# A change to a kernel

A Trainium2 kernel in raw Bass for eight cores. Each change is traced through the code before it is run; then its result is given, and at the end why.

## The inputs

From the reference program:

~~~python
kernel_name = 'mk_recurrent_d1_jaxref_2048_9c1908'
def setup_inputs(seed: int = 0):
    np.random.seed(seed)
    _w = jnp.asarray
    def _L0_attn_setup():
        import jax, jax.numpy as jnp
        import numpy as np
        B, T, FEATS, HEAD = (2, 2048, 2048, 16)
        DIM_HEAD = FEATS // HEAD
        EPS = float(jnp.finfo(jnp.float32).eps)
        def _rms_norm(u, g):
            return u * jax.lax.rsqrt(jnp.mean(u * u, axis=-1, keepdims=True) + EPS) * g
        key = jax.random.key(seed)
        kx, kw = jax.random.split(key)
        x = jax.random.normal(kx, (B, T, FEATS), dtype=jnp.float32)
        W = jax.random.normal(kw, (FEATS, FEATS), dtype=jnp.float32) / np.sqrt(FEATS)
        g1 = jnp.ones((DIM_HEAD,), dtype=jnp.float32)
        g2 = jnp.ones((DIM_HEAD,), dtype=jnp.float32)
        g3 = jnp.ones((DIM_HEAD,), dtype=jnp.float32)
        return {'x': x, 'W': W, 'g1': g1, 'g2': g2, 'g3': g3}
    _L0_attn_in = _L0_attn_setup()
    def _L0_ffn_setup():
        import jax, jax.numpy as jnp
        import numpy as np
        HIDDEN = 2048
        INTER = 8192
        B, S = (4, 1024)
        def _qmatmul(x, w_int8, scale):
            y = jnp.einsum('bsh,ho->bso', x, w_int8.astype(x.dtype))
            return y * scale
        key = jax.random.key(seed)
        ks = jax.random.split(key, 7)
        x = jax.random.normal(ks[0], (B, S, HIDDEN), dtype=jnp.float32)
        w_gate = jax.random.randint(ks[1], (HIDDEN, INTER), -128, 128, dtype=jnp.int32).astype(jnp.int8)
        w_up = jax.random.randint(ks[2], (HIDDEN, INTER), -128, 128, dtype=jnp.int32).astype(jnp.int8)
        w_down = jax.random.randint(ks[3], (INTER, HIDDEN), -128, 128, dtype=jnp.int32).astype(jnp.int8)
        s_gate = jax.random.uniform(ks[4], (INTER,), dtype=jnp.float32) * 0.02 + 0.001
        s_up = jax.random.uniform(ks[5], (INTER,), dtype=jnp.float32) * 0.02 + 0.001
        s_down = jax.random.uniform(ks[6], (HIDDEN,), dtype=jnp.float32) * 0.02 + 0.001
        return {'x': x, 'w_gate': w_gate, 'w_up': w_up, 'w_down': w_down, 's_gate': s_gate, 's_up': s_up, 's_down': s_down}
    _L0_ffn_in = _L0_ffn_setup()
    _d = {
        "L0_attn_x": _L0_attn_in["x"],
        "L0_attn_W": _L0_attn_in["W"],
        "L0_attn_g1": _L0_attn_in["g1"],
        "L0_attn_g2": _L0_attn_in["g2"],
        "L0_attn_g3": _L0_attn_in["g3"],
        "L0_ffn_w_gate": _L0_ffn_in["w_gate"],
        "L0_ffn_w_up": _L0_ffn_in["w_up"],
        "L0_ffn_w_down": _L0_ffn_in["w_down"],
        "L0_ffn_s_gate": _L0_ffn_in["s_gate"],
        "L0_ffn_s_up": _L0_ffn_in["s_up"],
        "L0_ffn_s_down": _L0_ffn_in["s_down"],
    }
    _x0 = _d["L0_attn_x"]
    _d["L0_attn_x"] = jax.random.normal(jax.random.fold_in(jax.random.key(seed), 1), (4, 2048, 2048), dtype=_x0.dtype)
    del _x0
    return _d
~~~

## The kernel

This version passes the check below. Parts that the changes do not touch are left out, as marked.

~~~python
import numpy as np
import ml_dtypes
import concourse.bass as bass
import concourse.mybir as mybir
from concourse.bass_utils import run_bass_kernel_spmd
from contextlib import ExitStack
F32 = mybir.dt.float32
BF16 = mybir.dt.bfloat16
I8 = mybir.dt.int8
AF = mybir.ActivationFunctionType
AX = mybir.AxisListType
ALU = mybir.AluOpType
KB = 1024
NTB = 16
NH = 16
NT = 2048
NC = 2048
ITOT = 8192
SEMAPHORES = (
    "ident_in", "small_in", "consts_set", "gq_set",
    "x_in0", "x_in1", "x_in2", "x_in3", "x_in4", "xT_in0", "xT_in1",
    "first_in0", "first_in1", "first_gate", "first_up", "first_tanh", "first_gated", "first_fused",
    "ln_part", "ln_mean", "ln_set", "ln_rstd", "xn_set", "xn_turned", "xnT_set", "xnT_copied",
    "w_done", "w_sq", "w_red", "w_rs", "rn_set",
    "shift_max", "shift_set",
    "rnT_in0", "rnT_in1", "rnTq_set", "att_done", "exp_done",
    "cs_done", "cs_copied", "s_all", "rs_set", "sel_set", "f_high", "f_set", "f_turned", "frow_set", "f_spread", "fbc_set", "z_set", "y_done", "y_set",
    "early_gate", "early_up", "early_tanh", "early_gated", "early_fused",
    "s_done", "s_staged", "s_out0", "s_out1",
    "sd_in", "gu_done", "silu_set", "fuse_set",
    "dn_group", "dn_done", "dn_scaled", "dn_silu", "dn_gated", "dn_out",
)
def build():
    nc = bass.Bass("TRN2", target_bir_lowering=False)
    x_in = nc.dram_tensor("x_in", [NT, NC], F32, kind="ExternalInput")
    wt_in = nc.dram_tensor("wt_in", [NC, NC], F32, kind="ExternalInput")
    ws_in = nc.dram_tensor("ws_in", [NC, NC], F32, kind="ExternalInput")
    g1_in = nc.dram_tensor("g1_in", [128, 1], F32, kind="ExternalInput")
    g2_in = nc.dram_tensor("g2_in", [128, 1], F32, kind="ExternalInput")
    g3_in = nc.dram_tensor("g3_in", [128, 1], F32, kind="ExternalInput")
    wgu_in = nc.dram_tensor("wgu_in", [64, 128, 2, 16, 128], I8, kind="ExternalInput")
    wd_in = nc.dram_tensor("wd_in", [64, 128, 4, 512], I8, kind="ExternalInput")
    sg_in = nc.dram_tensor("sg_in", [128, 64], F32, kind="ExternalInput")
    su_in = nc.dram_tensor("su_in", [128, 64], F32, kind="ExternalInput")
    sd_in = nc.dram_tensor("sd_in", [1, NC], F32, kind="ExternalInput")
    id_in = nc.dram_tensor("id_in", [128, 128], BF16, kind="ExternalInput")
    out_hbm = nc.dram_tensor("out", [1024, NC], F32, kind="ExternalOutput")
    s_dram = nc.dram_tensor("s_dram", [1024, NC], BF16, kind="Internal")
    base = (nc.sbuf_base + 31) & ~31
    def sb(name, shape, dtype, off):
        return nc.alloc_sbuf_tensor_at(name, shape, dtype, offset=base + off)
    xnT_lo = sb("xnT_lo", [128, 16, 1024], BF16, 0)
    rn = sb("rn", [128, 16, 2048], BF16, 32 * KB)
    whT = sb("whT", [128, 16, 2048], BF16, 96 * KB)
    E = sb("E", [128, 24, 1024], BF16, 96 * KB)
    fuse_a = sb("fuse_a", [128, 4, 1024], BF16, 192 * KB)
    fuse_b = sb("fuse_b", [128, 2, 1024], BF16, 203 * KB)
    fuse_c = sb("fuse_c", [128, 2, 1024], BF16, 156 * KB)
    fuse_d = sb("fuse_d", [128, 56, 1024], BF16, 32 * KB)
    fuse_e = sb("fuse_e", [128, 1024], BF16, 150 * KB)
    wgu_first = [sb(f"wgu_first{i}", [128, 2, 16, 128], BF16, 80 * KB + i * 8 * KB)
                 for i in range(2)]
    wgu = [sb(f"wgu{i}", [128, 2, 16, 128], BF16, 160 * KB + i * 8 * KB) for i in range(4)]
    wdb = [sb(f"wdb{i}", [128, 4, 512], BF16, 160 * KB + i * 4 * KB) for i in range(8)]
    silu_t = [sb(f"silu_t{i}", [128, 512], F32, 144 * KB + 2 * KB * i) for i in range(2)]
    sd_bc = sb("sd_bc", [128, 2048], F32, 0)
# ... lines 67 to 69 left out
    dsl = [sb(f"dsl{i}", [128, 512], F32, 24 * KB + i * 2 * KB) for i in range(2)]
    outs_t = [sb(f"outs_t{i}", [128, 512], F32, o * KB) for i, o in enumerate((28, 30, 144, 146))]
    x_t = [sb(f"x_t{i}", [128, 2048], F32, o)
           for i, o in enumerate((160 * KB, 168 * KB, 192 * KB, 32 * KB))]
    xn_t = [sb(f"xn_t{i}", [128, 2048], BF16, 176 * KB + i * 4 * KB) for i in range(2)]
    xnT_t = [sb(f"xnT_t{i}", [128, 16, 128], BF16, 184 * KB + i * 4 * KB) for i in range(2)]
    rnT = [sb(f"rnT{i}", [128, 16, 128], BF16, 160 * KB + i * 4 * KB) for i in range(2)]
    rnTq = [sb(f"rnTq{i}", [128, 16, 128], BF16, 168 * KB + i * 4 * KB) for i in range(2)]
    f_bc = sb("f_bc", [128, 1024], F32, 144 * KB)
    sel = sb("sel", [16, 8, 128], BF16, 148 * KB)
    early_e = sb("early_e", [128, 512], F32, 152 * KB)
    early_g = sb("early_g", [128, 512], F32, 154 * KB)
    ws = [sb(f"ws{i}", [128, 2048], BF16, o * KB) for i, o in enumerate(
        (160, 164, 168, 172, 128, 132, 136, 140, 104))]
    w_sq = [sb(f"w_sq{i}", [128, 512], F32, 203 * KB + i * 2 * KB) for i in range(2)]
    s_stage = [sb(f"s_stage{i}", [128, 2048], BF16, 96 * KB + i * 4 * KB) for i in range(2)]
    sml = 200 * KB
    gv = sb("gv", [128, 4], F32, sml + 64)
    ln_part = [sb(f"ln_part{i}", [128, 4, 6], F32, sml + 640 + 128 * i) for i in range(2)]
    ln_mv = [sb(f"ln_mv{i}", [128, 2], F32, sml + 96 + 32 * i) for i in range(2)]
    ln_sb = [sb(f"ln_sb{i}", [128, 2], F32, sml + 160 + 448 * i) for i in range(2)]
    S1 = [sb(f"S1_{i}", [128, 16], F32, sml + 192 + 64 * i) for i in range(2)]
    S2 = [sb(f"S2_{i}", [128, 16], F32, sml + 320 + 64 * i) for i in range(2)]
    Sc = sb("Sc", [128, 16], F32, sml + 448)
    rS = [sb(f"rS{i}", [128, 16], F32, sml + o) for i, o in enumerate((512, 2880))]
    f_hl = sb("f_hl", [128, 16], BF16, sml + 2944)
    shift = sb("shift", [128, 2], F32, sml + 576)
    ones_c = sb("ones_c", [128, 1], BF16, sml)
    eps = sb("eps", [128, 2], F32, sml + 32)
    rmsS = [sb(f"rmsS{i}", [128, 4], F32, sml + 896 + 32 * i) for i in range(2)]
    rsv = [sb(f"rsv{i}", [128, 8], F32, sml + 960 + 32 * i) for i in range(2)]
    sgv = sb("sgv", [128, 64], F32, sml + 1024)
    suv = sb("suv", [128, 64], F32, sml + 1280)
    ident = sb("ident", [128, 128], BF16, sml + 1536)
    gr1 = sb("gr1", [128, 128], F32, sml + 1792)
    hsg = sb("hsg", [128, 16], F32, sml + 2816)
    hgu = sb("hgu", [128, 16], F32, sml + 2976)
    frow = sb("frow", [16, 128], BF16, sml + 1792)
    gr2 = sb("gr2", [128, 128], F32, sml + 2304)
    with ExitStack() as ctx:
        PS = ctx.enter_context(nc.psum_tensor("PS", [128, 4096], F32))
        sem = {n: ctx.enter_context(nc.semaphore(n)) for n in SEMAPHORES}
        x_ld = [sem["x_in0"], sem["x_in1"], sem["x_in2"], sem["x_in3"]]
        xT_ld = [sem["xT_in0"], sem["xT_in1"]]
        wt_ld = [ctx.enter_context(nc.semaphore(f"wt_in{i}")) for i in range(8)]
        ws_ld = [ctx.enter_context(nc.semaphore(f"ws_in{i}")) for i in range(16)]
        wgu_ld = [ctx.enter_context(nc.semaphore(f"wgu_in{i}")) for i in range(4)]
        wd_ld = [ctx.enter_context(nc.semaphore(f"wd_in{i}")) for i in range(8)]
        xr_ld = [ctx.enter_context(nc.semaphore(f"xr_in{i}")) for i in range(4)]
        sb_ld = [ctx.enter_context(nc.semaphore(f"sb_in{i}")) for i in range(4)]
        o_st = [ctx.enter_context(nc.semaphore(f"out_st{i}")) for i in range(4)]
# ... lines 121 to 123 left out
        UNITS = ([(tb, q) for q in range(4) for tb in range(4)]
                 + [(tb, q) for tb in range(4, 14) for q in range(4)]
                 + [(14, 0), (14, 1), (15, 0), (15, 1), (14, 2), (14, 3), (15, 2), (15, 3)])
        def unit_bank(i):
            return 512 * ((i + 2) % 6)
        def x_place(tb):
            return tb if tb < 4 else tb % 2
        def x_landed(tb):
            return 16 if tb < 4 else 16 * ((tb - 4) // 2 + 2)
        def last_unit(tb):
            return max(i for i, (tile, q) in enumerate(UNITS) if tile == tb)
        def turn_bank(tb, grp):
            return (2 + 4 * (tb == 1) + grp) % 8
        SLOTS = 24
        def row_block(row):
            return (row + 8) % 16
        def slot_of(s):
            if s < 16:
                return 8 + s // 2, 8 * (s % 2)
            return s - 16, 0
        def e_slot(h, row):
            return (16 * h + row) % 24
        EARLY = 20
        Y_SLOT = (8, 9, 10, 11, 12, 13, 14, 15, 16, 17, 19, 20, 22, 23)
        FILL = (1, 1, 3, 1, 3, 3, 3, 3, 2, 2, 2, 2, 1, 1, 1, 1, 1, 1, 0, 0, 0, 0, 0, 0)
        FILL_0 = (8,) * 2 + (4,) * 15 + (3, 2, 3, 3, 2, 3, 4)
        SUMS = {17: (0,), 18: (1, 2), 19: (3,), 20: (4,), 21: (5, 6), 22: (7,)}
        def unit_in(h):
            return h + 2
        def U(e):
            return (1, 3)[e] if e < 2 else e + 2
        LATE = EARLY + 2
        def wgu_place(blk):
            return 2 + blk % 2 if blk < 11 else blk % 4
        def wgu_loads(blk):
            return sum(wgu_place(b) == wgu_place(blk) for b in range(blk + 1))
        def fuse_at(blk):
            if blk < 4:
                return fuse_a[:, blk, :]
            if blk < 6:
                return fuse_b[:, blk - 4, :]
            if blk < 8:
                return fuse_c[:, blk - 6, :]
            if blk == 10:
                return fuse_e[:, :]
            return fuse_d[:, {8: 1, 9: 3, 11: 0, 12: 2}.get(blk, blk - 9), :]
        def early_bank(e):
            return 512 * {0: 6, 2: 6, 18: 0}.get(e, 4)
        def late_bank(u):
            return 1024 * ((u - LATE) % 4)
        def down_bank(rt):
            return 512 * ((rt + 4) % 8)
        WS_ORDER = tuple(range(1, 16)) + (0,)
        def ws_half(fc, half):
            if 1 <= fc < 7 or fc == 15:
                return rn[:, 2 * min(fc, 7) + half, 1024:2048]
            return ws[fc - 7 if fc else 8][:, 1024 * half:1024 * (half + 1)]
        @block.tensor
        def pe(t):
            t.wait_ge(sem["ident_in"], 16)
            def turn_xn(tb, grp):
                t.wait_ge(sem["xn_set"], tb + 1)
                if tb >= 2:
                    t.wait_ge(sem["xnT_set"], 4 * (tb - 2) + grp + 1)
                ofs = 512 * turn_bank(tb, grp)
                for kk in range(4):
                    k = grp * 4 + kk
                    mm = t.matmul(
                        PS[:, ofs + kk * 128:ofs + (kk + 1) * 128],
                        xn_t[tb % 2][:, 128 * k:128 * (k + 1)], ident[:, :],
                        start=True, stop=True)
                mm.then_inc(sem["xn_turned"], 1)
            def first_matmuls(b, up, half):
                ofs = 512 * ((6 + 2 * b + up) % 8) + 256 * half
                for k in range(16):
# ... lines 199 to 206 left out
                if half:
                    mm.then_inc(sem["first_up" if up else "first_gate"], 1)
            for tb in range(2):
                for grp in range(4):
# ... lines 211 to 223 left out
            for i, (tb, q) in enumerate(UNITS):
# ... lines 225 to 231 left out
                for k in range(16):
# ... lines 233 to 236 left out
                    mm = t.matmul(PS[:, pofs:pofs + 512], lhsT,
                                  whT[:, k, 512 * q:512 * (q + 1)],
                                  start=(k == 0), stop=(k == 15))
                mm.then_inc(sem["w_done"], 1)
            def y_matmul(h, m):
                row, n = divmod(m, 2)
                if n == 0:
                    t.wait_ge(sem["z_set"], 16 * h + row + 1)
                if m == 0:
                    t.wait_ge(sem["fbc_set"], h + 1)
                mm = t.matmul(PS[:, 3072 + 512 * n:3584 + 512 * n],
                              rn[:, h, 128 * row_block(row):128 * (row_block(row) + 1)],
                              E[:, e_slot(h, row), 512 * n:512 * (n + 1)],
                              start=(row == 0), stop=(row == 15))
                if m == 31:
                    mm.then_inc(sem["y_done"], 1)
            def early_matmul(e, m):
                blk, half = divmod(U(e), 2)
                up, k = divmod(m, 16)
                pofs = early_bank(e) + 512 * up
                if m == 0:
                    t.wait_ge(wgu_ld[wgu_place(blk)], 16 * wgu_loads(blk))
                    if e == 0:
                        t.wait_ge(sem["first_fused"], 2)
                    elif e == 1:
                        t.wait_ge(sem["rn_set"], 64)
                    elif e == 2:
                        t.wait_ge(sem["early_fused"], 1)
                    elif e <= 17:
                        t.wait_ge(sem["cs_copied"], e - 2)
                    elif e == 19:
                        t.wait_ge(sem["cs_copied"], NH)
                elif m == 16:
                    if 3 <= e <= 17:
                        t.wait_ge(sem["frow_set"], e - 2)
                    elif e == 19:
                        t.wait_ge(sem["frow_set"], NH)
                mm = t.matmul(PS[:, pofs:pofs + 512], wgu[wgu_place(blk)][:, up, k, :],
                              xnT_lo[:, k, 512 * half:512 * (half + 1)],
                              start=(k == 0), stop=(k == 15))
                if m == 15:
                    mm.then_inc(sem["early_gate"], 1)
                elif m == 31:
                    mm.then_inc(sem["early_up"], 1)
            def y_row(h, row):
                for n in range(2):
                    y_matmul(h, 2 * row + n)
            def turn_f(h):
                t.wait_ge(sem["f_set"], h + 1)
                t.wait_ge(sem["early_fused"], h + 3)
                t.matmul(PS[0:16, 2560:2688], f_hl[:, :], ident[:, :],
                         start=True, stop=True).then_inc(sem["f_turned"], 1)
            def spread_f(h):
                t.wait_ge(sem["frow_set"], h + 1)
                if h >= 1:
                    t.wait_ge(sem["y_set"], h)
                else:
                    t.wait_ge(sem["sel_set"], 1)
                for jb in range(8):
                    mm = t.matmul(PS[:, 3072 + 128 * jb:3072 + 128 * (jb + 1)], sel[:, jb, :],
                                  frow[:, :], start=True, stop=True)
                mm.then_inc(sem["f_spread"], 1)
            t.wait_ge(sem["consts_set"], 3)
            for h in range(NH):
                t.wait_ge(sem["rnTq_set"], h + 1)
                fill = 0
                for s in range(SLOTS):
                    if h == 0 and s < 2:
                        t.wait_ge(sem["rn_set"], 60 + 2 * s)
                    if SLOTS * h + s >= 2:
                        t.wait_ge(sem["exp_done"], SLOTS * h + s - 1)
                    rb, first = slot_of(s)
                    for n in range(2):
                        mm = t.matmul(
                            PS[:, 1024 * (s % 2) + 512 * n:1024 * (s % 2) + 512 * (n + 1)],
                            rnTq[h % 2][:, rb, :],
                            rnT[h % 2][:, first + 4 * n:first + 4 * (n + 1), :],
                            start=True, stop=True)
                    mm.then_inc(sem["att_done"], 1)
                    if h >= 1:
                        if h >= 2 and s < 2:
                            y_row(h - 2, 14 + s)
                        if s == 2:
                            turn_f(h - 1)
                        elif s == 3:
                            spread_f(h - 1)
# ... lines 323 to 325 left out
                        if s in Y_SLOT:
                            y_row(h - 1, Y_SLOT.index(s))
                    else:
                        for m in range(fill, fill + FILL_0[s]):
                            early_matmul(m // 32, m % 32)
                        fill += FILL_0[s]
                    if s == 17:
                        t.wait_ge(sem["early_gated"], unit_in(h) + 1 if h >= 1 else 2)
                    for jb in SUMS.get(s, ()):
                        for row in range(8):
                            mm = t.matmul(PS[:, 2048 + jb:2049 + jb],
                                          E[:, e_slot(h, row), 128 * jb:128 * (jb + 1)],
                                          ones_c[:, :], start=(row == 0), stop=(row == 7))
                        if jb == 7:
                            mm.then_inc(sem["cs_done"], 1)
            y_row(NH - 2, 14)
            y_row(NH - 2, 15)
            t.wait_ge(sem["exp_done"], SLOTS * NH - 1)
            for m in range(32):
                if m == 4:
                    turn_f(NH - 1)
                elif m == 12:
                    spread_f(NH - 1)
                early_matmul(18, m)
            for row in range(2):
                y_row(NH - 1, row)
            t.wait_ge(sem["exp_done"], SLOTS * NH)
            for m in range(32):
                early_matmul(19, m)
# ... lines 355 to 357 left out
            for tb, part in ([(0, WS_ORDER[:14]), (1, WS_ORDER[:14]), (0, WS_ORDER[14:]),
                              (1, WS_ORDER[14:])] + [(tb, WS_ORDER) for tb in range(2, 8)]):
                pofs = (tb % 2) * 2048
                if tb == 1:
                    t.wait_ge(sem["early_fused"], EARLY)
                    t.wait_ge(sem["y_set"], NH)
                elif tb >= 2:
                    t.wait_ge(sem["s_staged"], tb - 1)
                for fc in part:
                    if tb == 0:
                        if 2 <= fc <= 11:
                            y_row(NH - 1, 4 + fc)
                        t.wait_ge(ws_ld[fc], 32)
                    lhsT = rn[:, fc, 128 * tb:128 * (tb + 1)]
                    for n in range(4):
                        mm = t.matmul(
                            PS[:, pofs + 512 * n:pofs + 512 * (n + 1)],
                            lhsT, ws_half(fc, n // 2)[:, 512 * (n % 2):512 * (n % 2 + 1)],
                            start=(fc == 1), stop=(fc == 0))
                    if fc == 0:
                        mm.then_inc(sem["s_done"], 1)
            for u in range(LATE, 128):
                blk, half = divmod(u, 2)
                pg = late_bank(u)
                w = wgu[wgu_place(blk)]
                if half == 0:
                    t.wait_ge(wgu_ld[wgu_place(blk)], 16 * wgu_loads(blk))
                if u == LATE:
# ... lines 386 to 394 left out
                for k in range(16):
                    mm = t.matmul(PS[:, pg + 512:pg + 1024], w[:, 1, k, :],
                                  xnT_lo[:, k, 512 * half:512 * (half + 1)],
                                  start=(k == 0), stop=(k == 15))
                mm.then_inc(sem["gu_done"], 1)
            for oc in range(4):
                for q in range(12):
                    grp = 16 * oc + q
                    t.wait_ge(wd_ld[grp % 8], 16 * (grp // 8 + 1))
                    for rt in range(8):
# ... lines 405 to 413 left out
                        if rt == 7:
                            mm.then_inc(sem["dn_group"], 1)
                for rt in range(8):
                    for q in range(12, 16):
# ... lines 418 to 427 left out
                        if q == 15:
                            mm.then_inc(sem["dn_done"], 1)
                        elif rt == 7:
                            mm.then_inc(sem["dn_group"], 1)
        @block.vector
        def dve(v):
            def gains():
# ... lines 435 to 446 left out
                v.tensor_scalar(shift[:, 0:1], shift[:, 0:1], -(128.0 ** 0.5), 64.0,
                                ALU.mult, ALU.add).then_inc(sem["shift_set"], 1)
                v.wait_ge(sem["shift_set"], 1)
                v.tensor_scalar_min(shift[:, 1:2], shift[:, 0:1], 0.0).then_inc(sem["shift_set"], 1)
                v.tensor_scalar_mul(hsg[:, :], sgv[:, 0:16], 0.5).then_inc(sem["gq_set"], 1)
                v.wait_ge(sem["gq_set"], 3)
                v.tensor_mul(hgu[:, :], hsg[:, :], suv[:, 0:16]).then_inc(sem["gq_set"], 1)
            def stats(tb):
                for c in range(4):
# ... lines 456 to 468 left out
            def copy_xnT(tb, grp):
                ofs = 512 * turn_bank(tb, grp)
                v.wait_ge(sem["xn_turned"], 4 * tb + grp + 1)
                v.tensor_copy(xnT_lo[:, 4 * grp:4 * (grp + 1), 128 * tb:128 * (tb + 1)],
                              PS[:, ofs:ofs + 512]).then_inc(sem["xnT_set"], 1)
            def first_gate(b):
                ofs = 512 * ((6 + 2 * b) % 8)
                v.wait_ge(sem["first_tanh"], b + 1)
                if b:
                    v.wait_ge(sem["first_fused"], b)
                v.scalar_tensor_tensor(
                    w_sq[1][:, :], w_sq[0][:, :], 1.0, PS[:, ofs:ofs + 512],
                    ALU.add, ALU.mult).then_inc(sem["first_gated"], 1)
            def first_product(b):
                ofs = 512 * ((7 + 2 * b) % 8)
                v.wait_ge(sem["first_gated"], b + 1)
                v.wait_ge(sem["first_up"], b + 1)
                v.scalar_tensor_tensor(
                    fuse_at(b)[:, 0:512], PS[:, ofs:ofs + 512],
                    hgu[:, b:b + 1], w_sq[1][:, :],
                    ALU.mult, ALU.mult).then_inc(sem["first_fused"], 1)
            def sums(i):
                v.wait_ge(sem["w_sq"], i + 1)
                v.reduce_sum(rmsS[i % 2][:, :],
                             bass.AP(w_sq[i % 2], 0, [[512, 128], [128, 4], [1, 128]]),
                             axis=AX.X).then_inc(sem["w_red"], 1)
            def norm(i):
                tb, q = UNITS[i]
                v.wait_ge(sem["w_rs"], 2 * i + 2)
                v.tensor_tensor(
                    bass.AP(rn, 4 * q * 2048 + tb * 128, [[32768, 128], [2048, 4], [1, 128]]),
                    bass.AP(PS, unit_bank(i), [[4096, 128], [128, 4], [1, 128]]),
                    bass.AP(rsv[i % 2], 0, [[8, 128], [1, 4], [0, 128]]),
                    ALU.mult).then_inc(sem["rn_set"], 1)
# ... lines 503 to 513 left out
            for b in range(2):
                first_gate(b)
                first_product(b)
            def turned_and_scaled(h):
                v.wait_ge(rnT_ld[h % 2], 16 * (h // 2 + 1))
                v.tensor_scalar_mul(rnTq[h % 2][:, :, :], rnT[h % 2][:, :, :],
                                    gv[:, 2:3]).then_inc(sem["rnTq_set"], 1)
            def row_sums(h):
                v.wait_ge(sem["exp_done"], SLOTS * (h + 1))
                v.wait_ge(sem["cs_copied"], h + 1)
                v.tensor_add(Sc[:, :], S1[h % 2][:, :], S2[h % 2][:, :]).then_inc(sem["s_all"], 1)
                v.wait_ge(sem["s_all"], h + 1)
                v.reciprocal(rS[h % 2][:, :], Sc[:, :]).then_inc(sem["rs_set"], 1)
                v.wait_ge(sem["rs_set"], h + 1)
                if h >= 1:
                    v.wait_ge(sem["f_turned"], h)
                v.tensor_copy(f_hl[:, 0:8], rS[h % 2][:, 0:8]).then_inc(sem["f_high"], 1)
                v.wait_ge(sem["f_high"], h + 1)
                v.tensor_sub(f_hl[:, 8:16], rS[h % 2][:, 0:8],
                             f_hl[:, 0:8]).then_inc(sem["f_set"], 1)
            def rows_of_f(h):
                v.wait_ge(sem["f_turned"], h + 1)
                if h >= 1:
                    v.wait_ge(sem["f_spread"], h)
                v.tensor_copy(frow[:, :], PS[0:16, 2560:2688]).then_inc(sem["frow_set"], 1)
            def keep_f(h):
                v.wait_ge(sem["f_spread"], h + 1)
                if h >= 1:
                    v.wait_ge(sem["z_set"], 16 * h)
                v.tensor_copy(f_bc[:, :], PS[:, 3072:4096]).then_inc(sem["fbc_set"], 1)
            def scale_row(h, row):
                if row == 0:
                    v.wait_ge(sem["fbc_set"], h + 1)
                rb = row_block(row)
                v.scalar_tensor_tensor(
                    E[:, e_slot(h, row), :], f_bc[:, :], rS[h % 2][:, rb:rb + 1],
                    E[:, e_slot(h, row), :], ALU.add, ALU.mult).then_inc(sem["z_set"], 1)
            def result(h):
                v.wait_ge(sem["y_done"], h + 1)
                v.tensor_scalar_mul(rn[:, h, 0:1024], PS[:, 3072:4096],
                                    gv[:, 3:4]).then_inc(sem["y_set"], 1)
            def early_gate(e):
                pofs = early_bank(e)
                v.wait_ge(sem["early_tanh"], e + 1)
                if e >= 1:
                    v.wait_ge(sem["early_fused"], e)
                v.scalar_tensor_tensor(
                    early_g[:, :], early_e[:, :], 1.0, PS[:, pofs:pofs + 512],
                    ALU.add, ALU.mult).then_inc(sem["early_gated"], 1)
            def early_product(e):
                blk, half = divmod(U(e), 2)
                pofs = early_bank(e) + 512
                v.wait_ge(sem["early_gated"], e + 1)
                v.wait_ge(sem["early_up"], e + 1)
                v.scalar_tensor_tensor(
                    fuse_at(blk)[:, 512 * half:512 * (half + 1)], PS[:, pofs:pofs + 512],
                    hgu[:, blk:blk + 1], early_g[:, :],
                    ALU.mult, ALU.mult).then_inc(sem["early_fused"], 1)
# ... lines 572 to 580 left out
            v.tensor_tensor(sel[:, :, :], bass.AP(ident, 0, [[128, 16], [1, 8], [0, 128]]),
                            bass.AP(ident, 8, [[128, 16], [1, 8], [0, 128]]),
                            ALU.add).then_inc(sem["sel_set"], 1)
            for h in range(NH):
                if h >= 1:
# ... lines 586 to 595 left out
                else:
                    early_gate(0)
                    early_product(0)
                if h + 1 < NH:
                    if h >= 1:
                        v.wait_ge(sem["att_done"], SLOTS * h)
                    turned_and_scaled(h + 1)
                if h >= 1:
                    for row in range(10, 12):
                        scale_row(h - 1, row)
                    early_product(unit_in(h))
                    for row in range(12, 15):
                        scale_row(h - 1, row)
                else:
                    early_gate(1)
                    early_product(1)
                    early_gate(2)
                v.wait_ge(sem["cs_done"], h + 1)
                v.tensor_copy(S2[h % 2][:, 0:8], PS[:, 2048:2056]).then_inc(sem["cs_copied"], 1)
                if h >= 1:
                    scale_row(h - 1, 15)
                else:
                    early_product(2)
            row_sums(NH - 1)
            result(NH - 2)
            rows_of_f(NH - 1)
            keep_f(NH - 1)
            for row in range(2):
                scale_row(NH - 1, row)
            for e in (18, 19):
                early_gate(e)
                early_product(e)
                for row in range(6 * (e - 18) + 2, 6 * (e - 17) + 2):
                    scale_row(NH - 1, row)
            for row in range(14, 16):
                scale_row(NH - 1, row)
            result(NH - 1)
            for tb in range(8):
                v.wait_ge(sem["s_done"], tb + 1)
                if tb >= 2:
                    v.wait_ge(s_st[tb % 2], 16 * (tb // 2))
                v.tensor_copy(s_stage[tb % 2][:, :],
                              PS[:, (tb % 2) * 2048:(tb % 2) * 2048 + 2048]).then_inc(sem["s_staged"], 1)
            for u in range(LATE, 128):
                blk, half = divmod(u, 2)
                pu = late_bank(u) + 512
                v.wait_ge(sem["gu_done"], u - LATE + 1)
                v.wait_ge(sem["silu_set"], u - LATE + 1)
                if u == 82:
                    v.wait_ge(s_st[0], 64)
                    v.wait_ge(s_st[1], 64)
                v.scalar_tensor_tensor(
                    fuse_at(blk)[:, 512 * half:512 * (half + 1)], PS[:, pu:pu + 512],
                    suv[:, blk:blk + 1], silu_t[u % 2][:, :],
                    ALU.mult, ALU.mult).then_inc(sem["fuse_set"], 1)
            v.wait_ge(sem["sd_in"], 16)
            def span(i):
                return (0, 512) if i < 31 else (256 * (i - 31), 256 * (i - 30))
            def scale_bank(i):
                oc, rt = divmod(min(i, 31), 8)
                a, b = span(i)
                v.wait_ge(sem["dn_done"], min(i, 31) + 1)
                if i >= 2:
                    v.wait_ge(sem["dn_out"], i - 1)
                v.tensor_tensor(dsc[i % 2][:, a:b], PS[:, down_bank(rt) + a:down_bank(rt) + b],
                                sd_bc[:, 512 * oc + a:512 * oc + b],
                                ALU.mult).then_inc(sem["dn_scaled"], 1)
            def gate_and_add(i):
# ... lines 664 to 673 left out
                v.tensor_tensor(outs_t[t4][:, a:b], dsc[i % 2][:, a:b], xr_t[t4][:, a:b],
                                ALU.add).then_inc(sem["dn_out"], 1)
            scale_bank(0)
            for i in range(33):
# ... lines 678 to 685 left out
        def act(s):
# ... lines 687 to 714 left out
            def root(i):
                s.wait_ge(sem["w_red"], i + 1)
                if i >= 2:
                    s.wait_ge(sem["rn_set"], i - 1)
                s.activation(rsv[i % 2][:, 0:4], rmsS[i % 2][:, :], AF.Ln, bias=eps[:, 1:2],
                             scale=1.0).then_inc(sem["w_rs"], 1)
                s.wait_ge(sem["w_rs"], 2 * i + 1)
                s.activation(rsv[i % 2][:, 0:4], rsv[i % 2][:, 0:4], AF.Exp, bias=0.0,
                             scale=-0.5).then_inc(sem["w_rs"], 1)
            def copy_xnT(tb, grp):
                ofs = 512 * turn_bank(tb, grp)
                s.wait_ge(sem["xn_turned"], 4 * tb + grp + 1)
                s.copy(xnT_lo[:, 4 * grp:4 * (grp + 1), 128 * tb:128 * (tb + 1)],
                       PS[:, ofs:ofs + 512]).then_inc(sem["xnT_copied"], 1)
# ... lines 729 to 744 left out
            for i in range(64):
# ... lines 746 to 753 left out
                if i >= 1:
                    root(i - 1)
                if i % 4 == 1 and 9 <= i < 57:
                    normalize((i - 9) // 4 + 4)
            s.wait_ge(sem["shift_set"], 2)
            def early_tanh(e):
                blk, pofs = U(e) // 2, early_bank(e)
                s.wait_ge(sem["early_gate"], e + 1)
                if e >= 1:
                    s.wait_ge(sem["early_gated"], e)
                s.activation(early_e[:, :], PS[:, pofs:pofs + 512], AF.Tanh, bias=0.0,
                             scale=hsg[:, blk:blk + 1]).then_inc(sem["early_tanh"], 1)
            for h in range(NH):
                for sl in range(SLOTS):
                    rb, first = slot_of(sl)
                    scores = PS[:, 1024 * (sl % 2):1024 * (sl % 2 + 1)]
                    s.wait_ge(sem["att_done"], SLOTS * h + sl + 1)
                    if first:
                        dst, total = scores, S2[h % 2][:, rb:rb + 1]
                    else:
                        dst, total = E[:, e_slot(h, (rb + 8) % 16), :], S1[h % 2][:, rb:rb + 1]
                    s.activation(dst, scores, AF.Exp, bias=shift[:, 1:2], scale=1.0,
                                 accum_out=total).then_inc(sem["exp_done"], 1)
                    if h == 0 and sl == 0:
                        root(63)
                    if h == 0 and sl in (2, 10, 18):
                        early_tanh(sl // 8)
                    elif h >= 1 and sl == 7:
                        early_tanh(unit_in(h))
            for e in range(18, EARLY):
# ... lines 784 to 800 left out
        def sp_queue(y):
            def load_x(tb):
                y.dma_start(out=x_t[x_place(tb)][:, :],
                            in_=x_in[128 * tb:128 * (tb + 1), :]).then_inc(x_ld[x_place(tb)], 16)
# ... lines 805 to 824 left out
            def turn(h):
                y.dma_start_transpose(
                    out=rnT[h % 2][:, :, :], in_=rn[:, h, :]).then_inc(rnT_ld[h % 2], 16)
            turn(0)
            for h in range(1, NH):
# ... lines 830 to 841 left out
            def load_x_and_s(i):
                oc, rt = divmod(i, 8)
                y.dma_start(out=xr_t[i % 4][:, :],
                            in_=x_in[128 * rt:128 * (rt + 1),
                                     512 * oc:512 * (oc + 1)]).then_inc(xr_ld[i % 4], 16)
                y.dma_start(out=s_sb[i % 4][:, :],
                            in_=s_dram[128 * rt:128 * (rt + 1),
                                       512 * oc:512 * (oc + 1)]).then_inc(sb_ld[i % 4], 16)
# ... lines 850 to 859 left out
            for i in range(4):
                y.wait_ge(o_st[i], 128 if i < 3 else 144)
        @block.gpsimd
        def pool(g):
            g.memset(eps[:, 0:1], 1e-5).then_inc(sem["consts_set"], 1)
            g.memset(eps[:, 1:2], 1.1920928955078125e-07).then_inc(sem["consts_set"], 1)
            g.memset(ones_c[:, :], 1.0).then_inc(sem["consts_set"], 1)
            g.wait_ge(x_ld[1], 16)
            for b in range(2):
# ... lines 869 to 879 left out
            def load_wgu(blk):
                if blk >= 2:
                    g.wait_ge(wgu_ld[wgu_place(blk)], 16 * (wgu_loads(blk) - 1))
                g.dma_start(out=wgu[wgu_place(blk)][:, :, :, :],
                            in_=wgu_in[blk, :, :, :, :]).then_inc(wgu_ld[wgu_place(blk)], 16)
            def load_ws(fc):
                for half in range(2):
                    g.dma_start(out=ws_half(fc, half),
                                in_=ws_in[128 * fc:128 * (fc + 1),
                                          1024 * half:1024 * (half + 1)]).then_inc(ws_ld[fc], 16)
            g.wait_ge(xT_ld[1], 96)
            load_wgu(0)
            g.wait_ge(sem["att_done"], 1)
            load_wgu(1)
            g.wait_ge(sem["early_up"], 1)
            load_wgu(2)
            for i in range(7):
                g.wait_ge(sem["early_up"], 2 * i + 2)
                load_wgu(i + 3)
                g.wait_ge(sem["y_set"], 2 * i + 2)
                if i >= 1:
                    load_ws(i)
            g.wait_ge(sem["early_up"], 16)
            load_wgu(10)
            g.wait_ge(sem["att_done"], SLOTS * (NH - 1))
            load_ws(7)
            load_ws(9)
            g.wait_ge(sem["early_up"], 18)
            load_wgu(11)
            g.wait_ge(sem["att_done"], SLOTS * NH)
            load_ws(8)
            load_ws(10)
            g.wait_ge(sem["y_done"], NH - 1)
            for fc in range(11, 15):
                load_ws(fc)
            g.wait_ge(sem["y_done"], NH)
            load_ws(15)
            load_ws(0)
            g.wait_ge(sem["s_done"], 8)
            for blk in range(12, 64):
                if blk >= 15:
                    g.wait_ge(sem["gu_done"], 2 * (blk - 14))
                load_wgu(blk)
            for grp in range(64):
                if grp < 8:
                    g.wait_ge(sem["gu_done"], 2 * (50 + grp // 2))
                else:
                    seen = grp - 7
                    g.wait_ge(sem["dn_group"], seen - seen // 16)
# ... lines 929 to 934 left out
_NC_CACHE = {}
def _get_nc():
    if "nc" not in _NC_CACHE:
        _NC_CACHE["nc"] = build()
    return _NC_CACHE["nc"]
def kernel(L0_attn_x, L0_attn_W, L0_attn_g1, L0_attn_g2, L0_attn_g3,
# ... lines 941 to 943 left out
    W = np.ascontiguousarray(np.asarray(L0_attn_W, dtype=np.float32))
# ... lines 945 to 982 left out
~~~

## The check

Each version is built for the chip and then run in the instruction-level simulator with its race detector on. The run must end, and the outputs must be finite and agree with the reference within bounds. A version can fail by a data race, a semaphore race, a deadlock, NaN or inf, wrong values, a read of memory that it has not written, or a refusal by the build. The simulator fills memory that was never written with NaN and refuses most reads of bytes that still belong to an earlier tile.

## Change 1, to the kernel above

~~~diff
--- before.py
+++ after.py
@@ -24,7 +24,7 @@
     "w_done", "w_sq", "w_red", "w_rs", "rn_set",
     "shift_max", "shift_set",
     "rnT_in0", "rnT_in1", "rnTq_set", "att_done", "exp_done",
-    "cs_done", "cs_copied", "s_all", "rs_set", "sel_set", "f_high", "f_set", "f_turned", "frow_set", "f_spread", "fbc_set", "z_set", "y_done", "y_set",
+    "cs_done", "cs_kept", "cs_copied", "s_all", "rs_set", "sel_set", "f_high", "f_set", "f_turned", "frow_set", "f_spread", "fbc_set", "z_set", "y_done", "y_set",
     "early_gate", "early_up", "early_tanh", "early_gated", "early_fused",
     "s_done", "s_staged", "s_out0", "s_out1",
     "sd_in", "gu_done", "silu_set", "fuse_set",
@@ -54,7 +54,8 @@
     whT = sb("whT", [128, 16, 2048], BF16, 96 * KB)
     E = sb("E", [128, 24, 1024], BF16, 96 * KB)
     fuse_a = sb("fuse_a", [128, 4, 1024], BF16, 192 * KB)
-    fuse_b = sb("fuse_b", [128, 2, 1024], BF16, 203 * KB)
+    fuse_b = sb("fuse_b", [128, 2, 1024], BF16, 202 * KB + 896)
+    XS = sb("XS", [128, 2560], BF16, 202 * KB + 896)
     fuse_c = sb("fuse_c", [128, 2, 1024], BF16, 156 * KB)
     fuse_d = sb("fuse_d", [128, 56, 1024], BF16, 32 * KB)
     fuse_e = sb("fuse_e", [128, 1024], BF16, 150 * KB)
@@ -92,7 +93,7 @@
     S2 = [sb(f"S2_{i}", [128, 16], F32, sml + 320 + 64 * i) for i in range(2)]
     Sc = sb("Sc", [128, 16], F32, sml + 448)
     rS = [sb(f"rS{i}", [128, 16], F32, sml + o) for i, o in enumerate((512, 2880))]
-    f_hl = sb("f_hl", [128, 16], BF16, sml + 2944)
+    f_hl = sb("f_hl", [128, 16], BF16, sml + 2304)
     shift = sb("shift", [128, 2], F32, sml + 576)
     ones_c = sb("ones_c", [128, 1], BF16, sml)
     eps = sb("eps", [128, 2], F32, sml + 32)
@@ -103,7 +104,7 @@
     ident = sb("ident", [128, 128], BF16, sml + 1536)
     gr1 = sb("gr1", [128, 128], F32, sml + 1792)
     hsg = sb("hsg", [128, 16], F32, sml + 2816)
-    hgu = sb("hgu", [128, 16], F32, sml + 2976)
+    hgu = sb("hgu", [128, 16], F32, sml + 2560)
     frow = sb("frow", [16, 128], BF16, sml + 1792)
     gr2 = sb("gr2", [128, 128], F32, sml + 2304)
     with ExitStack() as ctx:
@@ -141,13 +142,18 @@
             if s < 16:
                 return 8 + s // 2, 8 * (s % 2)
             return s - 16, 0
+        def column_blocks(s):
+            rb, first = slot_of(s)
+            if not first:
+                return (0, 4)
+            return (12, 8) if rb < 12 else (12,)
         def e_slot(h, row):
             return (16 * h + row) % 24
         EARLY = 20
         Y_SLOT = (8, 9, 10, 11, 12, 13, 14, 15, 16, 17, 19, 20, 22, 23)
         FILL = (1, 1, 3, 1, 3, 3, 3, 3, 2, 2, 2, 2, 1, 1, 1, 1, 1, 1, 0, 0, 0, 0, 0, 0)
         FILL_0 = (8,) * 2 + (4,) * 15 + (3, 2, 3, 3, 2, 3, 4)
-        SUMS = {17: (0,), 18: (1, 2), 19: (3,), 20: (4,), 21: (5, 6), 22: (7,)}
+        SUMS = {17: (8, 9, 10, 11), 18: (0, 1), 19: (2,), 20: (3, 4), 21: (5,), 22: (6, 7)}
         def unit_in(h):
             return h + 2
         def U(e):
@@ -161,21 +167,23 @@
             if blk < 4:
                 return fuse_a[:, blk, :]
             if blk < 6:
-                return fuse_b[:, blk - 4, :]
-            if blk < 8:
-                return fuse_c[:, blk - 6, :]
+                return fuse_c[:, blk - 4, :]
             if blk == 10:
                 return fuse_e[:, :]
-            return fuse_d[:, {8: 1, 9: 3, 11: 0, 12: 2}.get(blk, blk - 9), :]
+            if blk == 63:
+                return fuse_b[:, 0, :]
+            return fuse_d[:, {6: 5, 7: 7, 8: 1, 9: 3, 11: 0, 12: 2, 13: 4, 14: 6}.get(blk, blk - 7), :]
         def early_bank(e):
             return 512 * {0: 6, 2: 6, 18: 0}.get(e, 4)
         def late_bank(u):
             return 1024 * ((u - LATE) % 4)
         def down_bank(rt):
             return 512 * ((rt + 4) % 8)
-        WS_ORDER = tuple(range(1, 16)) + (0,)
+        WS_ORDER = tuple(range(2, 15)) + (1, 15, 0)
         def ws_half(fc, half):
-            if 1 <= fc < 7 or fc == 15:
+            if fc == 1:
+                return fuse_b[:, half, :]
+            if 2 <= fc < 7 or fc == 15:
                 return rn[:, 2 * min(fc, 7) + half, 1024:2048]
             return ws[fc - 7 if fc else 8][:, 1024 * half:1024 * (half + 1)]
         @block.tensor
@@ -263,8 +271,10 @@
                     elif e == 2:
                         t.wait_ge(sem["early_fused"], 1)
                     elif e <= 17:
+                        t.wait_ge(sem["cs_kept"], e - 2)
                         t.wait_ge(sem["cs_copied"], e - 2)
                     elif e == 19:
+                        t.wait_ge(sem["cs_kept"], NH)
                         t.wait_ge(sem["cs_copied"], NH)
                 elif m == 16:
                     if 3 <= e <= 17:
@@ -305,12 +315,11 @@
                         t.wait_ge(sem["rn_set"], 60 + 2 * s)
                     if SLOTS * h + s >= 2:
                         t.wait_ge(sem["exp_done"], SLOTS * h + s - 1)
-                    rb, first = slot_of(s)
-                    for n in range(2):
+                    rb = slot_of(s)[0]
+                    for n, cb in enumerate(column_blocks(s)):
                         mm = t.matmul(
                             PS[:, 1024 * (s % 2) + 512 * n:1024 * (s % 2) + 512 * (n + 1)],
-                            rnTq[h % 2][:, rb, :],
-                            rnT[h % 2][:, first + 4 * n:first + 4 * (n + 1), :],
+                            rnTq[h % 2][:, rb, :], rnT[h % 2][:, cb:cb + 4, :],
                             start=True, stop=True)
                     mm.then_inc(sem["att_done"], 1)
                     if h >= 1:
@@ -332,10 +341,15 @@
                     if s == 17:
                         t.wait_ge(sem["early_gated"], unit_in(h) + 1 if h >= 1 else 2)
                     for jb in SUMS.get(s, ()):
-                        for row in range(8):
-                            mm = t.matmul(PS[:, 2048 + jb:2049 + jb],
-                                          E[:, e_slot(h, row), 128 * jb:128 * (jb + 1)],
-                                          ones_c[:, :], start=(row == 0), stop=(row == 7))
+                        if jb < 8:
+                            parts = [E[:, e_slot(h, row), 128 * jb:128 * (jb + 1)]
+                                     for row in range(8)]
+                        else:
+                            parts = [XS[:, 512 * row + 128 * (jb - 8):512 * row + 128 * (jb - 7)]
+                                     for row in range(4)]
+                        for i, part in enumerate(parts):
+                            mm = t.matmul(PS[:, 2048 + jb:2049 + jb], part, ones_c[:, :],
+                                          start=(i == 0), stop=(i == len(parts) - 1))
                         if jb == 7:
                             mm.then_inc(sem["cs_done"], 1)
             y_row(NH - 2, 14)
@@ -373,7 +387,7 @@
                         mm = t.matmul(
                             PS[:, pofs + 512 * n:pofs + 512 * (n + 1)],
                             lhsT, ws_half(fc, n // 2)[:, 512 * (n % 2):512 * (n % 2 + 1)],
-                            start=(fc == 1), stop=(fc == 0))
+                            start=(fc == WS_ORDER[0]), stop=(fc == 0))
                     if fc == 0:
                         mm.then_inc(sem["s_done"], 1)
             for u in range(LATE, 128):
@@ -520,6 +534,7 @@
                                     gv[:, 2:3]).then_inc(sem["rnTq_set"], 1)
             def row_sums(h):
                 v.wait_ge(sem["exp_done"], SLOTS * (h + 1))
+                v.wait_ge(sem["cs_kept"], h + 1)
                 v.wait_ge(sem["cs_copied"], h + 1)
                 v.tensor_add(Sc[:, :], S1[h % 2][:, :], S2[h % 2][:, :]).then_inc(sem["s_all"], 1)
                 v.wait_ge(sem["s_all"], h + 1)
@@ -611,7 +626,9 @@
                     early_product(1)
                     early_gate(2)
                 v.wait_ge(sem["cs_done"], h + 1)
-                v.tensor_copy(S2[h % 2][:, 0:8], PS[:, 2048:2056]).then_inc(sem["cs_copied"], 1)
+                v.tensor_copy(S2[h % 2][:, 0:8], PS[:, 2048:2056]).then_inc(sem["cs_kept"], 1)
+                v.tensor_tensor(S2[h % 2][:, 12:16], PS[:, 2056:2060], S2[h % 2][:, 12:16],
+                                ALU.add).then_inc(sem["cs_copied"], 1)
                 if h >= 1:
                     scale_row(h - 1, 15)
                 else:
@@ -769,7 +786,14 @@
                     scores = PS[:, 1024 * (sl % 2):1024 * (sl % 2 + 1)]
                     s.wait_ge(sem["att_done"], SLOTS * h + sl + 1)
                     if first:
-                        dst, total = scores, S2[h % 2][:, rb:rb + 1]
+                        total = S2[h % 2][:, rb:rb + 1]
+                        if h >= 1 and sl == 1:
+                            s.wait_ge(sem["cs_done"], h)
+                        if rb < 12:
+                            dst = XS[:, 512 * (rb - 8):512 * (rb - 8) + 1024]
+                        else:
+                            scores = PS[:, 1024 * (sl % 2):1024 * (sl % 2) + 512]
+                            dst = scores
                     else:
                         dst, total = E[:, e_slot(h, (rb + 8) % 16), :], S1[h % 2][:, rb:rb + 1]
                     s.activation(dst, scores, AF.Exp, bias=shift[:, 1:2], scale=1.0,
@@ -897,7 +921,7 @@
                 g.wait_ge(sem["early_up"], 2 * i + 2)
                 load_wgu(i + 3)
                 g.wait_ge(sem["y_set"], 2 * i + 2)
-                if i >= 1:
+                if i >= 2:
                     load_ws(i)
             g.wait_ge(sem["early_up"], 16)
             load_wgu(10)
@@ -909,6 +933,8 @@
             g.wait_ge(sem["att_done"], SLOTS * NH)
             load_ws(8)
             load_ws(10)
+            g.wait_ge(sem["cs_done"], NH)
+            load_ws(1)
             g.wait_ge(sem["y_done"], NH - 1)
             for fc in range(11, 15):
                 load_ws(fc)
~~~

### Trace

**Step 1. The diff in order.**
- Semaphores: adds `cs_kept`.
- `fuse_b` moves from 203 KB to 202 KB + 896, and `XS` (2560 bf16, 5120 bytes) starts at the same place.
- `f_hl` moves to sml+2304 and `hgu` to sml+2560.
- `column_blocks` and `SUMS` change which score columns and column sums are made.
- `fuse_at`: blocks 4, 5 go to `fuse_c`, 63 to `fuse_b`, 6 and 7 to `fuse_d` slots 5 and 7, the rest to `blk - 7`.
- `WS_ORDER` and `ws_half`: fc 1 sits in `fuse_b` and is used fourteenth.
- PE: extra `cs_kept` waits, scores by `column_blocks`, sums from `XS`, start flag at `WS_ORDER[0]`.
- DVE: a wait in `row_sums`, and a second PSUM read adding into S2[12:16].
- ACT: exp writes to `XS`, with a wait on `cs_done`.
- Pool: `load_ws(1)` moves after `cs_done` = 16.

**Step 2. Space.** `XS` ends at 206848+896+5120 = 212864 bytes. The usable size is 208 KiB = 212992, so 128 bytes remain for `base`. The value of `nc.sbuf_base` is not printed; this stays a small open risk. Below it, `rS[1]` ends at sml+2944 = 202 KB + 896, exactly where `XS` begins.

**Step 3. Moved small buffers.** `gr2` covers sml+2304 to 2816, so `f_hl` (2304..2336) and `hgu` (2560..2624) lie inside it. Is `gr2` still live? Its users are in `gains`, partly left out. The `hgu` write follows `v.wait_ge(sem["shift_set"], 1)` and the gq_set wait for 3. Nothing printed reads `gr2` later, and `f_hl` is first written in `row_sums(0)`. No printed conflict.

**Step 4. Arithmetic of the sums.** Slots 1, 3, 5, 7 have rb 8..11 and columns (12, 8). Slot 1 writes XS[0:1024], with blocks 12..15 in the first half and 8..11 in the second. Slot 3 writes XS[512:1536], and slot 7 writes XS[1536:2560]. Each later write replaces only the earlier second half, so XS[512r:512r+512] holds blocks 12..15 of row block 8+r. Slots 9, 11, 13, 15 compute only blocks 12..15. The new sums for jb 8..11 give blocks 12..15 over rows 8..11, which by symmetry is what S2[12:16] lacks. The values are right.

**Step 5. Order on `XS`.** Is slot 3's write ordered after slot 1's overlapping write? ACT waits for att_done 24h+4; PE issued that matmul after exp_done 24h+2, which includes slot 1. Yes. PE reads at s=17 after exp_done 24h+16. Head h's first `XS` write waits for cs_done h, raised by jb 7, the last sum of the previous head. Matmuls complete in program order, by the Trainium skill's TensorE page, so that covers the `XS` reads. PE raised it at s=22 of the preceding head, so no cycle forms.
Against `w_sq` (203..207 KB): `root(63)` at h=0, sl=0 waits for w_red 64, before slot 1 writes. All those reads are finished.

**Step 6. PSUM bank 4 and S2.** The groups at 2056..2059 run one after another and each closes before the next start. A start clears written bits, not data, so finished columns survive. PE waits for early_gated before them. DVE waits for cs_done h+1 and reads 2048:2056, then 2056:2060. The add has one PSUM and one SBUF input, fp32, which is legal. ACT's S2[12:16] values were finished by exp_done 24h+21, observed by PE before cs_done. The next matmul in bank 4 waits for both new counts, and `row_sums` waits for both before reading S2.

**Step 7. fc 1 in `fuse_b`.** Pool loads it after cs_done 16, so the last `XS` readers are done. `WS_ORDER` is 2..14, 1, 15, 0; its first 14 end with 1. `y_row` still runs for fc 2..11 as rows 6..15. The group starts at fc 2 and ends at fc 0. PE waits for ws_ld[1] at 32. Closed.

**Step 8. Early blocks of `fuse_at`.** Blocks 4, 5 use 156..160 KB from head 4 on; `whT` is spent by then. Block 6 is written at heads 8 and 9 into slot 5, which is rn[:, 2, 1024:2048]; DVE waited for y_done 3 in `result(2)`. Block 7 uses rn[:, 3, 1024:2048] at heads 10 and 11. The old fc 1 load there is gone, and fc 2 uses slots 9 and 11. Slots 0..7 are each named once, and blocks 15..62 fill 8..55. No duplicate.

**Step 9. Late blocks against what lay there.** Slot n starts at 32+2n KB, so slot 32 is 96 KB. There lies `s_stage[0]` (96..100 KB, slots 32, 33), then `s_stage[1]` (slots 34, 35). These are sources of the stores to `s_dram`. The guard is:
`if u == 82: v.wait_ge(s_st[0], 64); v.wait_ge(s_st[1], 64)`.
Before the change, block 41 went to slot 41-9 = 32, and u = 82 is block 41, half 0. The guard fitted exactly. Now slot 32 belongs to block 39, since 39-7 = 32, hence u = 78. Blocks 39 and 40 (u = 78..81) write all of `s_stage[0]` before the guard.

**Step 10. Does another line order it?** In the staging loop `v.wait_ge(s_st[tb % 2], 16 * (tb // 2))` reaches 48 at tb = 6. That proves the stores of tb 0, 2, 4 only; the fourth store, of tb 6, raises s_st[0] to 64. At u = 78 DVE waits for gu_done 57 and silu_set 57. Printed PE waits on this path concern weights. Pool's wgu loads wait for s_done and gu_done, neither being a store completion. The PE lines at `u == LATE`, the ACT silu lines and the SP store lines are left out; none printed gives DVE this completion. By the Trainium skill's DMA page, only the full increment of a DMA's semaphore shows that the DMA is finished, so s_staged or issue order cannot stand in. The fourth store's read of `s_stage[0]` and DVE's write at u = 78 are unordered on printed lines.

**Step 11. Remaining late places.** Slots 36, 37 (`ws[8]`) and those from 48 on held S operands read before s_done 8, which DVE awaited. Slot 55 ends at 144 KB, below `silu_t`. Block 63 overwrites fc 1 after the S product. No fault.

**Step 12. Weighing.** The attention changes are carefully ordered. The one fault is the two-slot shift of `fuse_d` with the guard left at u = 82: a write-after-read race on `s_stage[0]` at 96 KB. In time the store may well be over, giving right values, but a detector that follows semaphore order should report it. Space and the left-out waits are the lesser uncertainties. The forecast is a data race.

Verdict before the run: it fails with a data race (chance of passing: 10 in 100).

### Result

The version was refused by the build.

~~~text
AssertionError: SBUF tensor XS_49 [224256, 229376) overlaps the runtime-reserved last 8 bytes [229368, 229376) of each SBUF partition; it must end at or below offset 229368
  line 1001, in kernel: nc = _get_nc()
  line 964, in _get_nc: _NC_CACHE["nc"] = build()
  line 58, in build: XS = sb("XS", [128, 2560], BF16, 202 * KB + 896)
  line 51, in sb: return nc.alloc_sbuf_tensor_at(name, shape, dtype, offset=base + off)
~~~

## Trying a fix

The message refuses `XS_49`, bytes 224256 to 229376, because it must end by 229368. `XS` starts at 202 * KB + 896 = 207744, so `base` is 224256 - 207744 = 16512. Its 5120 bytes overrun the limit by 8. The change's new buffer and offset set this off; step 2 judged only the 208 KiB total. Slot 7 writes up to element 2560, so the buffer cannot shrink. It must start lower, but `rS[1]` ends where it begins. `rS[1]` can use sml + 2624 to 2688, inside `gr2` and behind `hgu`; its first write, in `row_sums(1)`, comes long after the likely last use of `gr2`. `XS` then starts 32 bytes lower. Step 9's fault would show next: block 39 reaches `s_stage[0]` at u = 78, so the guard moves there.

~~~diff
--- before.py
+++ after.py
@@ -56,5 +56,5 @@
     fuse_a = sb("fuse_a", [128, 4, 1024], BF16, 192 * KB)
     fuse_b = sb("fuse_b", [128, 2, 1024], BF16, 202 * KB + 896)
-    XS = sb("XS", [128, 2560], BF16, 202 * KB + 896)
+    XS = sb("XS", [128, 2560], BF16, 202 * KB + 864)
     fuse_c = sb("fuse_c", [128, 2, 1024], BF16, 156 * KB)
     fuse_d = sb("fuse_d", [128, 56, 1024], BF16, 32 * KB)
@@ -93,5 +93,5 @@
     S2 = [sb(f"S2_{i}", [128, 16], F32, sml + 320 + 64 * i) for i in range(2)]
     Sc = sb("Sc", [128, 16], F32, sml + 448)
-    rS = [sb(f"rS{i}", [128, 16], F32, sml + o) for i, o in enumerate((512, 2880))]
+    rS = [sb(f"rS{i}", [128, 16], F32, sml + o) for i, o in enumerate((512, 2624))]
     f_hl = sb("f_hl", [128, 16], BF16, sml + 2304)
     shift = sb("shift", [128, 2], F32, sml + 576)
@@ -659,5 +659,5 @@
                 v.wait_ge(sem["gu_done"], u - LATE + 1)
                 v.wait_ge(sem["silu_set"], u - LATE + 1)
-                if u == 82:
+                if u == 78:
                     v.wait_ge(s_st[0], 64)
                     v.wait_ge(s_st[1], 64)
~~~

`XS` now covers 224224 to 229344, 24 bytes below the limit, and starts above `hsg`. `rS[1]` overlaps only `gr2`, whose readers are left out but likely finish before `shift_set` reaches 2. The earlier guard awaits both staging stores before block 39 writes at 96 KB and adds no cycle on printed lines. Left-out uses of `gr2` and waits remain the risk; a pass is likely. Chance of passing: 86 in 100.

The patched version passed the check.

The check passes: `XS` fits and the space shared by `rS[1]` and `gr2` raised no report; the patched version was not run on a chip. That the users of `gr2` finish earlier was called likely from left-out lines. The patch cures the refusal and keeps the change: `XS` starts 32 bytes lower, in space that `rS[1]` left. The guard at u = 78 awaits both staging stores four units sooner. No run tested that hunk alone, so its need is not proven. `rS[1]` could perhaps also sit at sml + 2048, above `frow` and inside `gr1`, if the left-out uses of `gr1` are over by `row_sums(1)`; no run tried it.

## Why change 1 failed

The deciding rule comes from the message alone: the builder keeps the last 8 bytes of each partition, and a tensor placed by offset may not reach into them.

Before the change, the printed tensors that reached highest there were `fuse_b` and the two `w_sq` tensors, 4096 bytes from 203 KB. With the implied `base` they ended at 228480, which left 888 bytes below the limit.

On a chip. The build refuses this version, so no program exists and nothing reaches a chip.

The trace in hindsight. Step 2 went wrong in weight. It counted "128 bytes remain for `base`" and closed with "this stays a small open risk", with `nc.sbuf_base` unprinted. The Trainium skill's SBUF page takes 16 KiB of scratch from 224 KiB. If `nc.sbuf_base` lies at all above those 16 KiB, the 128 bytes shrink. The `base` implied by the message, which is `nc.sbuf_base` rounded up to a multiple of 32, is 16384 + 128, so the whole margin was gone even before the reserved bytes.

Neither `nc.sbuf_base` nor the reserve could be read from the printed lines. Still, so thin a margin called for more than a low rank. Step 12 ranked a race first, though a refused build comes before any race.

Step 1 is inexact where it sends "the rest to `blk - 7`": the table in `fuse_at` also places blocks 8, 9 and 11 to 14, and only blocks 15 to 62 go to `blk - 7`, as Step 8 has it.

Steps 9 and 10 hold on their arithmetic. The race they forecast stays likely but unshown: the build stopped the failing version first, and the patched version already had the earlier guard.

To carry over. When a change adds, moves or enlarges a hand-addressed SBUF tensor near the top of the partition, add base, offset and size in bytes and compare with the builder's own limit, here 229368. When the margin is some hundred bytes and the base is not printed, weigh a refusal by the build before any race, since it comes first.
